# A change to a kernel

A Trainium2 kernel in raw Bass. Each change is traced through the code before it is run; then its result is given, and at the end why.

## The inputs

From the reference program:

~~~python
kernel_name = 'mk_gnn_resnorm_d4_gnn_r64_8df693'
~~~

The reference program's inputs, by name, type and shape:

~~~text
x: float32 [100000, 64]
src: int32 [25000]
dst: int32 [25000]
edge_attr_16: float32 [25000, 16]
edge_weight: float32 [25000]
L0_gnn_W1: float32 [64, 80]
L0_gnn_W2: float32 [64, 64]
L0_gnn_attn: float32 [128]
L0_gnn_bias: float32 [64]
L1_gnn_W_phys: float32 [64, 64]
L1_gnn_W_neur: float32 [64, 64]
L1_gnn_att_w: float32 [128]
L1_gnn_channel_fusion: float32 []
L1_gnn_mlp_w1: float32 [128, 64]
L1_gnn_mlp_b1: float32 [128]
L1_gnn_mlp_w2: float32 [64, 128]
L1_gnn_mlp_b2: float32 [64]
L1_gnn_ln1_g: float32 [64]
L1_gnn_ln1_b: float32 [64]
L1_gnn_ln2_g: float32 [64]
L1_gnn_ln2_b: float32 [64]
L2_gnn_W: float32 [64, 64]
L2_gnn_b: float32 [64]
~~~

## The kernel

This version passes the check below. Parts that the changes do not touch are left out, as marked.

~~~python
import concourse.bass as bass
from concourse import mybir
from contextlib import ExitStack
fp32 = mybir.dt.float32
i32 = mybir.dt.int32
ALU = mybir.AluOpType
ACT = mybir.ActivationFunctionType
AX = mybir.AxisListType
def gnn_resnorm_kernel(nc, x, src, dst, edge_attr, edge_weight, W1, W2, attn, bias0, W_phys, W_neur, att_w,
                       fusion, mlp_w1, mlp_b1, mlp_w2, mlp_b2, ln1_g, ln1_b, ln2_g, ln2_b, L2_W, L2_b, out):
    N, D = x.shape
    E, DE = edge_attr.shape
    HID = mlp_w1.shape[0]
    P = 125
    TC = E // P
    GC = 8
    NG = TC // GC
    Q = GC // 2
    EW = Q * P
    QB = TC // 2
    GE = GC * P
    NB = 1024
    NBLK = -(-N // NB)
    RW = 136
    NL = 3
# ... lines 26 to 34 left out
    GROUPS = range(NG)
    def dram(name, shape):
        return nc.dram_tensor(name, shape, fp32).ap()
# ... lines 38 to 45 left out
    with ctx:
# ... lines 47 to 49 left out
        def S(name):
            if name not in names:
                names[name] = ctx.enter_context(nc.semaphore(name))
            return names[name]
# ... lines 54 to 57 left out
        rdst, rsrc, rmisc = rr[:, :, 0:D], rr[:, :, D:2 * D], rr[:, :, 2 * D:RW]
# ... lines 59 to 64 left out
        msg = [wk[:, 2 * GE + 1024 * j:2 * GE + 1024 * j + 1024] for j in range(2)]
        rec = [wk[:, 2 * GE + 2048 + GC * RW * j:2 * GE + 2048 + GC * RW * (j + 1)] for j in range(2)]
        w_ = [wk[:, 512 * j:512 * j + 512] for j in range(12)]
        LANES = range(NL)
        b_x1, b_h, b_s = ([sb(f"{n}{l}", [128, 512]) for l in LANES] for n in ("b_x1", "b_h", "b_s"))
        b_gl = [sb(f"b_gl{l}", [128, 1024]) for l in LANES]
        e_a, e_b, e_c, e_d, q_a, q_b = (sb(n, [128, 512]) for n in ("e_a", "e_b", "e_c", "e_d", "q_a", "q_b"))
        ring = [e_b, e_c, e_d]
# ... lines 73 to 91 left out
        src_i, dst_i, dpos_i, rank_i, sfin_i = (sb(n, [128, TC], i32) for n in ("src_i", "dst_i", "dpos_i", "rank_i", "sfin_i"))
        spos_i, fidx_i, dps_i = src_i, dst_i, dpos_i
# ... lines 94 to 104 left out
        sdot, vsum, rs_c = (sb(n, [P, 2, GC]) for n in ("sdot", "vsum", "rs_c"))
        r5c = sb("r5c", [P, TC])
        r6c = r5c
# ... lines 108 to 123 left out
        e0, e1 = bank(6), bank(7)
        def col(v, n=128):
            return vec[0:n, v:v + 1]
        def bc(a, d):
            return a.unsqueeze(2).broadcast_to((a.shape[0], a.shape[1], d))
        def t3(a, c=GC):
            return a.rearrange("p (c d) -> p c d", c=c)
        def row8(r):
            return rowc[0:P, r, :].unsqueeze(1).broadcast_to((P, GC, D))
        def grp(a, g):
            return a[:, g * GC:g * GC + GC]
        def play(*programs):
            at = [(next(p), j) for j, p in enumerate(programs)]
            live = {j: t for t, j in at if t is not None}
            while live:
                j = min(live, key=lambda k: (live[k], k))
                t = next(programs[j], None)
                if t is None:
# ... lines 142 to 150 stand in the diff
                name, eng, us, *rest = part.split()
                mark = {c: [r[1:] for r in rest if r[0] == c] for c in "+-<"}
                prev = mark["<"][0].split(",") if mark["<"] else [steps[-1][0]] if steps else []
                steps.append((name, eng, float(us), mark["+"], mark["-"], [(key, p, 0.0) for p in prev] + list(deps.get(name, ()))))
# ... lines 155 to 172 stand in the diff
        for m in range(2):
            unit(("sm", m), 0, "add dve .5;t pe .8 +e0;copy dve .45 -e0;max dve .75;" + HOPS_ + ";wt pe 2 +e0 +e1;wc dve 1.6 -e0 -e1" +
                 (";wt2 pe 1.2 +e1;wc2 dve 1.4 -e1" if m else ""),
# ... lines 176 to 189 stand in the diff
            layer, g = n // NG, n % NG
            two = None if n < 2 else ("dst", n - NG - 2) if NG + 2 <= n < 2 * NG + 2 else ("main", n - 2)
            done = "a" if two and two[0] == "dst" else "sum"
            deps = {k: list(v) for k, v in deps.items()}
            if two:
                after = list(after) + [(two, done, 0)]
                deps.setdefault("same", []).append((two, done, EDGES_IN))
            if layer != 1:
                one = ("main", n - 1)
                if g:
# ... lines 200 to 263 stand in the diff
            in_turn("main", layer * NG, layer * NG + NG)
# ... lines 265 to 270 stand in the diff
        uses = {"e0": [], "e1": []}
        held = []
        on = {}
        def use(b, t):
            return sorted(uses[b]).index(t)
# ... lines 276 to 285 left out
        def make_plan():
            free = dict(START)
            spare = {"e0": START["pe"], "e1": START["pe"]}
            lane_free, x_free, last, lane_of = [START["pe"] for _ in LANES], [-1e9 for _ in LANES], [None for _ in LANES], {}
            end, at_, jobs = {}, {k: {} for k in order}, [[] for _ in LANES]
            on.update({k: {} for k in order})
            left, then, ready = {}, {}, {}
# ... lines 293 to 330 left out
            while any(opened.values()):
                best = None
                for eng, steps_ in opened.items():
# ... lines 334 to 337 left out
                    wait = max(GRACE, SAME_TABLE) if eng == "act" else GRACE
# ... lines 339 to 343 left out
                _, engs, us, takes, gives, _ = units[key]["steps"][name]
                on[key][name] = eng
                if "|" not in engs:
                    us = us * slow(eng, t) + switch(eng, name)
                if eng == "act":
                    table[0] = TABLES.get(name, table[0])
# ... lines 350 to 356 stand in the diff
                end[key, name] = done + .1
                for r in takes:
                    if r == "lane":
# ... lines 360 to 396 left out
        at, jobs = make_plan()
# ... lines 398 to 406 left out
        def ringed(n):
            return S(f"ringed{n % 3}"), 128 * (n // 3 + 1)
        steps = [0]
# ... lines 410 to 832 left out
            nc.vector.tensor_copy(grp(score, g), e0[0:P, 0:GC]).then_inc(S("e0_free"), 1)
# ... lines 834 to 912 left out
            nc.vector.tensor_reduce(vsum[:, 1, :], t3(q_a[0:P, :]), AX.X, ALU.add).then_inc(S("src_var"), 1)
# ... lines 914 to 943 left out
        def prep_dve(dve, t, k, vc):
            step = [0]
            def own(ins):
                step[0] = stepped(ins)
            def ready():
                dve.wait_ge(S("dve_step"), step[0])
# ... lines 950 to 970 left out
            nc.vector.tensor_copy(vc[0:P + 2, :], e0[0:P + 2, 0:TC]).then_inc(S("e0_free"), 1)
# ... lines 972 to 990 left out
            nc.vector.tensor_copy(rflags[:, 0:2, :].rearrange("d f c -> d (f c)"), e0[0:D, 0:2 * TC]).then_inc(S("e0_free"), 1)
# ... lines 992 to 1019 left out
        def softmax_pe(pe, t, m):
# ... lines 1021 to 1028 left out
            for j, (step, arrays) in enumerate((("wt", (m1, m2)),) if m == 0 else (("wt", (m1, m2)), ("wt2", (m1, m2)))):
# ... lines 1030 to 1032 left out
                if j == 0:
                    pe.wait_ge(S("e0_free"), use("e0", t[step]))
# ... lines 1035 to 1045 left out
        def softmax_dve(dve, t, m):
            step = [0]
            def own(ins):
                step[0] = stepped(ins)
                dve.wait_ge(S("dve_step"), step[0])
            def rowscan(k, flags, start, op0, op1):
# ... lines 1052 to 1059 left out
                dve.wait_ge(S("e1_free"), use("e1", t[f"hop{k % 4}a"]) + 1)
                dve.drain().then_inc(S("hop_rows"), 1)
# ... lines 1062 to 1067 stand in the diff
            settled(dve)
            nc.vector.tensor_tensor(score[:, :], score[:, :], r5c[:, :], ALU.add).then_inc(S("scored"), 1)
            yield t["copy"]
            dve.wait_ge(S("sm_scores_ps"), m + 1)
            nc.vector.tensor_copy(sc_b, e0[0:QB, 0:2 * P]).then_inc(S("e0_free"), 1)
            yield t["max"]
            dve.wait_ge(S("e0_free"), use("e0", t["t"]) + 1)
# ... lines 1075 to 1082 left out
            dve.wait_ge(S("e1_free"), use("e1", t["hop0b"]) + 1)
# ... lines 1084 to 1142 left out
            nc.vector.tensor_copy(alpha[:, 1, :], e0[0:P, 0:TC]).then_inc(S("e0_free"), 1)
# ... lines 1144 to 1262 left out
        def main2_dve(dve, n, t):
            g = n - 2 * NG
            yield t["msg"]
            message(dve, n, rdst, disd, g)
            yield t["same"]
            same_of(dve, n, vcs, g)
            a = rdst[0:P, GC * g:GC * g + GC, :]
            yield t["cen"]
            nc.vector.tensor_tensor(a, a, row8(R_C2), ALU.add).then_inc(S("dst_centred"), 1)
            yield t["var"]
            dve.wait_ge(S("dst_sq"), NG + g + 1)
            nc.vector.tensor_reduce(vsum[:, 0, :], t3(e_d[0:P, :]), AX.X, ALU.add).then_inc(S("dst_var"), 1)
            yield t["nrm"]
            dve.wait_ge(S("dst_rstd"), NG + g + 1)
            k = stepped(nc.vector.reciprocal(sdot[:, 0, :], rs_c[:, 0, :]))
            nc.vector.tensor_tensor(a, a, bc(rs_c[:, 0, :], D), ALU.mult).then_inc(S("x3_none"), 1)
            dve.wait_ge(S("dve_step"), k)
            nc.vector.tensor_tensor(grp(r6c, g), sdot[:, 0, :], grp(r6c, g), ALU.mult)
            yield t["out"]
            dve.wait_ge(S("agg_rows"), n - NG + 1)
            dve.wait_ge(*gathered(2, g))
            uu = t3((q_a, q_b)[g % 2][0:P, :])
            nc.vector.tensor_tensor(uu, t3(e1[0:P, :]), rsrc[0:P, GC * g:GC * g + GC, :], ALU.add).then_inc(S("e1_free"), 1)
            dve.wait_ge(S("e1_free"), use("e1", t["rows"]) + 1)
            nc.vector.tensor_tensor(uu, uu, row8(R_C2), ALU.add).then_inc(S("src_centred"), 1)
            yield t["v"]
            dve.wait_ge(S("src_sq"), NG + g + 1)
            nc.vector.tensor_reduce(vsum[:, 1, :], t3(ring[g % 2][0:P, :]), AX.X, ALU.add).then_inc(S("src_var"), 1)
            yield t["fin"]
            dve.wait_ge(S("src_rstd"), NG + g + 1)
            nc.vector.tensor_tensor(rsrc[0:P, GC * g:GC * g + GC, :], uu, bc(rs_c[:, 1, :], D), ALU.mult).then_inc(S("x3_src"), 1)
        def main2_act(act, n, t):
# ... lines 1295 to 1299 left out
            nc.scalar.activation(t3(e_d[0:P, :]), rdst[0:P, GC * g:GC * g + GC, :], ACT.Square).then_inc(S("dst_sq"), 1)
# ... lines 1301 to 1309 left out
            nc.scalar.activation(ring[g % 2][0:P, :], (q_a, q_b)[g % 2][0:P, :], ACT.Square).then_inc(S("src_sq"), 1)
            yield t["rs"]
            act.wait_ge(S("src_var"), NG + g + 1)
            nc.scalar.activation(rs_c[:, 1, :], vsum[:, 1, :], ACT.Abs_reciprocal_sqrt, bias=col(EPSV, P),
                                 scale=1.0 / D).then_inc(S("src_rstd"), 1)
        def main2_sp(sp, n, t):
            g = n - 2 * NG
# ... lines 1317 to 1329 stand in the diff
            yield t["msg"]
            message(dve, n, rdst, rmisc[0:P, :, 0], g)
            yield t["same"]
            same_of(dve, n, vcs, g)
            yield t["out"]
            dve.wait_ge(S("agg_rows"), n - NG + 1)
            uu = t3((q_a, q_b)[g % 2][0:P, :])
# ... lines 1337 to 1353 stand in the diff
                                 scale=1.0 / D).then_inc(S("src_rstd"), 1)
# ... lines 1355 to 1361 stand in the diff
            return a[o:o + 2 * FLAT].rearrange("(f p l) -> p f l", f=4, l=128)
        def f3(a):
# ... lines 1364 to 1367 left out
        def ix_hop_pe(pe, t, k, a):
            yield t
            pe.wait_ge(S("ix_swap"), k + 1)
            pe.wait_ge(S("e1_free"), use("e1", t))
# ... lines 1372 to 1383 left out
        def index_sp(sp):
# ... lines 1385 to 1387 left out
            sp.dma_start(sfl.bitcast(i32)[0:full, :], src[0:full * 256].rearrange("(p f) -> p f", f=256)).then_inc(S("ix_in"), 16)
            sp.dma_start(sfl.bitcast(i32)[full:full + 1, 0:E - full * 256], src[full * 256:E].rearrange("(o f) -> o f", o=1)).then_inc(
# ... lines 1390 to 1393 left out
            sp.dma_start(d[:, 0:128], dst[0:FLAT // 2].rearrange("(p f) -> p f", f=128)).then_inc(S("ix_in"), 16)
            sp.dma_start(d[0:rows_, 128:256], dst[FLAT // 2:FLAT // 2 + rows_ * 128].rearrange("(p f) -> p f", f=128)).then_inc(
                S("ix_in"), 16)
            sp.dma_start(d[rows_:rows_ + 1, 128:128 + over - rows_ * 128],
                         dst[FLAT // 2 + rows_ * 128:E].rearrange("(o f) -> o f", o=1)).then_inc(S("ix_in"), 16)
            sp.dma_start(sc_b.bitcast(i32).rearrange("q (h p) -> q h p", h=2), src.rearrange("(h q p) -> q h p", h=2, q=QB)).then_inc(
# ... lines 1400 to 1410 stand in the diff
            yield IX["join"] - 3
            sp.wait_ge(S("list_st"), 64)
            sp.dma_start(f3(w_[5][:, 256:512]), flat(slist, 1)).then_inc(S("ix_b"), 16)
# ... lines 1414 to 1420 stand in the diff
            yield IX["keys"] + 4
            sp.wait_ge(S("keys_st"), 48)
# ... lines 1423 to 1437 stand in the diff
            yield at["sm", 1]["add"] - 15
            sp.dma_start(br3(ew_b), edge_weight.rearrange("(h q p) -> q h p", h=2, q=QB)).then_inc(S("ew_in"), 16)
        def index_dve(dve):
            clk, step = [IX["sort1"]], [0]
# ... lines 1442 to 1450 left out
            def ready():
                dve.wait_ge(S("dve_step"), step[0])
# ... lines 1453 to 1461 left out
            def cp(o, a):
                ready()
                own(nc.vector.tensor_copy(o, a))
# ... lines 1465 to 1473 left out
            def sort(a, b, tmp, dt):
                yield tick(dt)
                ts(b, a, sgn[:, 0:1], None, ALU.mult)
                a, b = b, a
                for lg in range(1, 9):
                    for s in range(lg - 1, -1, -1):
                        yield from stage(a, b, 1 << s, dt, s == lg - 1)
                        a, b = b, a
                for m in range(7):
                    yield tick(dt)
                    ts(b, a, sgn[:, m + 1:m + 2], None, ALU.mult)
                    a, b = b, a
                    for bit in range(m, 4, -1):
                        d = 1 << bit
                        yield tick(2 * dt)
                        ready()
                        for q in range(0, 128, 2 * d):
                            nc.vector.tensor_copy(tmp[q:q + d, :], a[q + d:q + 2 * d, :])
                            ins = nc.vector.tensor_scalar(tmp[q + d:q + 2 * d, :], a[q:q + d, :], -1.0, None, ALU.mult)
                        own(ins)
                        yield tick(dt)
                        stt(b, a, sgn[:, 3 + bit:4 + bit], tmp, ALU.mult, ALU.min)
                        yield tick(dt)
                        ts(a, b, sgn[:, 3 + bit:4 + bit], None, ALU.mult)
                    yield tick(dt)
                    ready()
                    own(nc.vector.transpose(b, a))
                    a, b = b, a
                    for bit in range(min(m, 4), -1, -1):
                        yield from stage(a, b, 1 << bit, dt)
                        a, b = b, a
                    yield tick(dt)
                    ready()
                    own(nc.vector.transpose(b, a))
                    a, b = b, a
                    for s in range(7, -1, -1):
                        yield from stage(a, b, 1 << s, dt)
                        a, b = b, a
                return a
# ... lines 1513 to 1523 left out
            def undo_stage(a, b, j, m, done=None):
# ... lines 1525 to 1536 left out
                if done:
                    ready()
                    nc.vector.nop().then_inc(S(done), 1)
# ... lines 1540 to 1564 left out
            ts(gi, sf, float(HALF), None, ALU.is_ge)
# ... lines 1566 to 1572 stand in the diff
            yield tick(0.5)
            ts(ei, bits, FLAT - 1, None, ALU.bitwise_and)
            cp(w_[11][:, 256:512], ei)
# ... lines 1576 to 1586 left out
            ts(kf, kf, -1.0, HALF - 1.0, ALU.mult, ALU.add)
# ... lines 1588 to 1594 stand in the diff
            ts(a[:, 0:256], dfl.bitcast(i32), 2.0, None, ALU.mult)
# ... lines 1596 to 1600 left out
            for hop, h in ((0, "h1"), (1, "h2")):
                yield until(h)
                for j in (64, 32, 16, 8, 4, 2, 1):
                    first, last = j == 64, j == 1
                    if first:
# ... lines 1606 to 1608 left out
                        dve.wait_ge(S("e1_free"), use("e1", IX[h]) + 1)
                        a, b = b, a
                    yield from join_stage(a, b, j, level, "ix_swap" if last and hop == 0 else None)
                    a, b, level = b, a, level + 1
            yield until("keys")
# ... lines 1614 to 1620 stand in the diff
                    v = lambda y: f3(y)[:, f, ::-1] if back else f3(y)[:, f, :]
                    ins = nc.vector.tensor_tensor_scan(v(o), ones, v(data), start, ALU.mult, op)
                own(ins)
            def whole(k, o, back, op):
# ... lines 1625 to 1639 left out
                nc.vector.nop().then_inc(S("e1_free"), 1)
                nc.vector.nop().then_inc(S("hop_rows"), 1)
# ... lines 1642 to 1646 left out
                nc.vector.nop().then_inc(S("e1_free"), 1)
# ... lines 1648 to 1716 left out
            for hop, h in ((2, "h3"), (3, "h4")):
                for j in (1, 2, 4, 8, 16, 32, 64):
                    first, last = j == 1 and hop == 3, j == 64
                    if first:
# ... lines 1721 to 1724 left out
                        dve.wait_ge(S("e1_free"), use("e1", IX["h3"]) + 1)
# ... lines 1726 to 1732 left out
            dve.wait_ge(S("e1_free"), use("e1", IX["h4"]) + 1)
# ... lines 1734 to 1738 left out
            nc.vector.nop().then_inc(S("masks_free"), 1)
# ... lines 1740 to 1743 left out
            cp(w_[0], wi)
            yield tick(1.2)
# ... lines 1746 to 1752 stand in the diff
            yield tick(0.6)
            k2 = pair[0].bitcast(i32)
            ts(w_[3][:, 0:256].bitcast(i32), W[:, 256:512], FLAT - 1, None, ALU.bitwise_and)
            stt(k2[:, 0:256], ei, 15, w_[3][:, 0:256].bitcast(i32), ALU.logical_shift_left, ALU.bitwise_or)
            yield tick(0.6)
            yield from address(w_[3], X["io"], w_[9], w_[2], 256)
# ... lines 1759 to 1775 stand in the diff
                loads = ((m1, q_dpos), (m2, q_rank), (sc_b, q_spos), (q_a[0:QB, 0:2 * P], q_ddeg))
            else:
                loads = ((q_a[0:QB, 0:2 * P], q_dps), (q_a[0:QB, 2 * P:4 * P], q_sdeg))
# ... lines 1779 to 1785 left out
        def prep2_dve(dve, t, k):
            step = [0]
            def own(ins):
                step[0] = stepped(ins)
                dve.wait_ge(S("dve_step"), step[0])
            deg, rs, fin = (q_a[0:QB, 0:2 * P], q_b[0:QB, 0:2 * P], q_a[0:QB, 2 * P:4 * P]) if k == 0 else (None, None, q_b[0:QB, 0:2 * P])
            yield t["a"]
            dve.wait_ge(S("prep2_in"), (64, 96)[k])
            if k == 0:
                nc.vector.tensor_scalar(rs, deg, 1.0, None, ALU.max).then_inc(S("prep2_deg"), 1)
# ... lines 1796 to 1811 left out
                nc.vector.tensor_copy(rank_i[0:P, :], e0[0:P, TC:2 * TC]).then_inc(S("e0_free"), 1)
# ... lines 1813 to 1816 left out
                nc.vector.tensor_copy(diss[:, :], e0[0:P, TC:2 * TC]).then_inc(S("e0_free"), 1)
# ... lines 1818 to 1821 left out
            nc.vector.tensor_copy((fidx_f, sfin_i)[k][0:P, :], e0[0:P, 0:TC]).then_inc(S("e0_free"), 1)
            dve.drain().then_inc(S("prep2_done"), 1)
        def prep2_pe(pe, t, k):
            fin = (q_a[0:QB, 2 * P:4 * P], q_b[0:QB, 0:2 * P])[k]
# ... lines 1826 to 1856 left out
        MAIN = ([(g, at["main", g]) for g in GROUPS], [(n, at["main", n]) for n in range(2 * NG, 3 * NG)],
# ... lines 1858 to 1872 left out
        def setup_loads(act):
            act.wait_ge(S("cleared"), 1)
            n = 0
            def get(o, a):
                nonlocal n
                act.dma_start(o, a).then_inc(S("loaded"), 16)
                n += 16
# ... lines 1880 to 1950 left out
        def signs_dve(dve):
            step = [0]
            def own(ins):
                step[0] = stepped(ins)
                dve.wait_ge(S("dve_step"), step[0])
# ... lines 1956 to 1960 left out
            own(ins)
# ... lines 1962 to 1968 stand in the diff
            sp_programs += [lists_sp(sp, t0, k, (dlist, slist)[k]) for k, t0 in LISTS]
# ... lines 1970 to 1972 left out
            sp_programs += [carry_sp(sp, at["lay", layer], layer) for layer in range(4)]
            sp_programs += [edges_sp(sp, n, dlist if n < 2 * NG else slist, t0) for n, t0 in EDGES]
# ... lines 1975 to 1984 stand in the diff
            pool.wait_ge(S("pool_c"), 1)
# ... lines 1986 to 1991 left out
            def at(ap):
                return bass.IndirectOffsetOnAxis(ap=ap, axis=0)
            def gather(o, tab, ix, s, rows_n=None):
                kw = {} if rows_n is None else dict(bounds_check=rows_n - 1, oob_is_err=False)
                pool.indirect_dma_start(out=o, out_offset=None, in_=tab, in_offset=at(ix), **kw).then_inc(s, 16)
            def scatter(tab, rows_n, ix, a, s):
                pool.indirect_dma_start(out=tab, out_offset=at(ix), in_=a, in_offset=None, bounds_check=rows_n - 1,
                                        oob_is_err=False).then_inc(s, 16)
            pool.wait_ge(S("src_ready"), 1)
            pool.sem_inc(S("pool_turn"))
            for g in GROUPS:
                if g >= 2:
                    pool.wait_ge(*gathered(0, g - 2))
                    pool.sem_inc(S("pool_turn"))
# ... lines 2006 to 2008 left out
            pool.sem_inc(S("pool_turn"))
# ... lines 2010 to 2022 left out
            for g in GROUPS:
                if g >= 3:
                    pool.wait_ge(*ringed(g - 3))
                    pool.wait_ge(S("xs_sum"), g - 2)
                    pool.sem_inc(S("pool_turn"))
                for k in range(GC):
                    gather(ring[g % 3][:, D * k:D * k + D], x0tab, dpos_i[:, GC * g + k:GC * g + k + 1], ringed(g)[0])
            for g in GROUPS:
# ... lines 2031 to 2033 left out
                pool.sem_inc(S("pool_turn"))
# ... lines 2035 to 2037 left out
            for g in GROUPS:
                pool.wait_ge(S(f"r_in{g // 5}"), 160)
                pool.wait_ge(*gathered(2, g - 2))
                pool.sem_inc(S("pool_turn"))
# ... lines 2042 to 2046 left out
            for g in GROUPS:
                pool.wait_ge(*gathered(3, g - 2))
                pool.sem_inc(S("pool_turn"))
                for b in range(GC * g, GC * g + GC):
# ... lines 2051 to 2063 stand in the diff
            pe_programs += [prep_pe(pe, at["prep", k], k, (vcd, vcs)[k]) for k in range(2)]
            pe_programs += lanes(pe, dense_pe, src_pe, dst_pe)
# ... lines 2066 to 2084 left out
        def _(dve):
# ... lines 2086 to 2108 left out
            dve_programs = [srcix_dve(dve), signs_dve(dve), setup_dve(dve), index_dve(dve)]
# ... lines 2110 to 2113 left out
            dve_programs += [carry_dve(dve, at["lay", layer], layer) for layer in range(4)]
            dve_programs += [prep2_dve(dve, at["prep2", k], k) for k in range(2)]
# ... lines 2116 to 2123 stand in the diff
        'L1_gnn_mlp_w2', 'L1_gnn_mlp_b2', 'L1_gnn_ln1_g', 'L1_gnn_ln1_b', 'L1_gnn_ln2_g', 'L1_gnn_ln2_b', 'L2_gnn_W',
        'L2_gnn_b']
def kernel(**inputs):
# ... lines 2127 to 2132 left out
    for name in _INS:
# ... lines 2134 to 2137 left out
        args.append(nc.dram_tensor(f"in_{name}_dram", a.shape, _mybir.dt.from_np(a.dtype), kind="ExternalInput").ap())
    shape = inputs["x"].shape
    args.append(nc.dram_tensor("out_0_dram", shape, _mybir.dt.float32, kind="ExternalOutput").ap())
# ... lines 2141 to 2143 left out
~~~

## The check

Each version is built for the chip and then run in the instruction-level simulator with its race detector on. The run must end, and the outputs must be finite and agree with the reference within bounds. A version can fail by a data race, a semaphore race, a deadlock, NaN or inf, wrong values, a read of memory that it has not written, or a refusal by the build. The simulator fills memory that was never written with NaN and refuses most reads of bytes that still belong to an earlier tile.

## Change 1, to the kernel above

~~~diff
--- before.py
+++ after.py
@@ -142,9 +142,11 @@
                     del live[j]
                 else:
                     live[j] = t
-        IX = dict(sort1=62, join=247, h1=254, h2=270, keys=286, cb=300, la=314, fb=328, nb=342, eb=356, derive=370, undo=402,
-                  h3=418, h4=436, out=446, pack=453, sort2=462, end=690)
+        IX = dict(sort1=62, join=232, h1=239, h2=254, keys=269, cb=281, la=293, fb=305, nb=317, eb=329, derive=341, undo=368,
+                  h3=384, h4=402, out=410, pack=416, sort2=424, end=602)
         units, order = {}, []
+        STAGED = 3
+        FINAL = [("only", g) for g in GROUPS] + [("src", g) for g in GROUPS]
         def unit(key, rank, text, after=(), **deps):
             steps = []
             for part in text.split(";"):
@@ -155,18 +157,20 @@
             steps[0][5].extend(after)
             units[key] = dict(rank=rank, steps={s_[0]: s_ for s_ in steps})
             order.append(key)
-        MLP = ("w1 pe 1.3;gelu act 1.1;w2 pe 2.1;sq3 act .7;j3 pe 1.2;r3 act .7;mt dve .75;d pe 1.2;v dve .75;sq4 act .65;"
-               "j4 pe 1.2;r4 act .7{};x2 dve .7;")
+        MLP = ("w1 pe 1.15;gelu act 1.1;w2 pe 2.1;sq3 act .7;j3 pe 1.13;r3 act .7;mt dve .75;d pe 1.13;v dve .75;sq4 act .63;"
+               "j4 pe 1.13;r4 act .7{};x2 dve .7;")
         LAST_MLP = MLP.format(" -lane")
         MLP = MLP.format("")
         LANDED, STORED, EDGES_IN = 1.8, 4.5, 5.0
+        unit(("packed", 0), 0, f"t sp {IX['sort2'] + 8}")
+        unit(("ordered", 0), 0, f"t sp {IX['end'] - IX['sort2']}", [(("packed", 0), "t", 0)])
         for g in GROUPS:
-            unit(("u1", g), 0, "t pool 12.2", [(("u1", g - 1), "t", 0)] if g else ())
-            unit(("u2", g), 0, "t pool 12.2", [(("u2", g - 1) if g else ("u1", NG - 1), "t", 0)])
+            unit(("u1", g), 0, "t pool 10.5", [(("u1", g - 1), "t", 0)] if g else ())
+            unit(("u2", g), 0, "t pool 10.7", [(("u2", g - 1) if g else ("u1", NG - 1), "t", 0)])
             p = [(("l0", g - 1), k, 0) for k in ("f", "fl", "s")] if g else [None] * 3
-            unit(("l0", g), 2, "xt pe .5 +e0;xc act .6 -e0;et pe .4 +e0;ec act .35 -e0;f pe 2.2 +e1;fc act .6 -e1;fl dve .75;"
-                 "s pe 1 +e0;out dve .2 -e0", [(("u1", g), "t", LANDED)], **(dict(xc=p[:1], fc=p[1:2], fl=p[2:]) if g else {}))
-            unit(("l0d", g), 2, "a dve .75;b dve 1.45", [(("u2", g), "t", LANDED)] + ([(("l0d", g - 1), "b", 0)] if g else []))
+            unit(("l0", g), 2, "xt pe .68 +e0;xc act .6 -e0;et pe .4 +e0;ec act .3 -e0;f pe 2.05 +e1;fc act .6 -e1;fl dve .7;"
+                 "s pe 1.1 +e0;out dve .2 -e0", [(("u1", g), "t", LANDED)], **(dict(xc=p[:1], fc=p[1:2], fl=p[2:]) if g else {}))
+            unit(("l0d", g), 2, "a dve .7;b dve 1.41", [(("u2", g), "t", LANDED)] + ([(("l0d", g - 1), "b", 0)] if g else []))
         HOPS_ = ";".join("hop{0} dve {1};hop{0}a pe .7 +e1;hop{0}s dve .8 -e1;hop{0}b pe .4 +e1;hop{0}c dve {2} -e1".format(k, h, c)
                          if k != 2 else "exp act .5;sum dve .75;hop2 dve .2;hop2a pe .7 +e1;hop2s dve .8 -e1;hop2b pe .4 +e1;hop2c dve 2.4 -e1"
                          for k, h, c in ((0, .2, 2.2), (1, .2, 1.9), (2, .2, 2.4), (3, .2, 4.8)))
@@ -176,14 +180,14 @@
                  [(("l0", g), "out", 0) for g in GROUPS] + [(("l0d", g), "b", 0) for g in GROUPS] if m == 0 else
                  [(("src", g), "h", 0) for g in GROUPS] + [(("xd1", g), "dot", 0) for g in GROUPS])
         def ends_unit(layer, after, **deps):
-            us = .3 * GC if layer == 1 else .27 * GC
+            us = .23 * GC
             both = " +e1" if layer == 1 else ""
             unit(("lay", layer), 0, ";".join(f"b{g} pe {us}" + (" +e0" + both if g == 0 else "") for g in GROUPS) +
                  ";scan dve {} -e0{};t pe 1 +e1;copy dve .5 -e1".format(4.5 if layer == 1 else 2.3, both.replace("+", "-")), after, **deps)
         ends_unit(0, [(("sm", 0), "wc", 0)])
         CARRIED = 3.5
         MAIN_A = "msg dve .7;same dve 1.2;"
-        MAIN_B = "sum pe 1.8 +e0;copy act .6 -e0;rows pe 1.1 +e1;"
+        MAIN_B = "sum pe 1.4 +e0;copy act .6 -e0;rows pe 1.2 +e1;"
         PREP2 = "a dve 1.8;rs act .5;b dve .5;p pe 2.4 +e0 +e1;c dve 1.6 -e0 -e1;q pe .5 +e0;d dve .4 -e0"
         def sums_unit(n, text, after, **deps):
             before_ = {0: ("main", n - 2), 1: ("dst", n - NG - 2), 2: ("main", n - 2), 3: ("main", n - 2)}
@@ -200,64 +204,69 @@
                     deps.setdefault("copy", []).append((one, "rows", 0))
             unit(("dst", g) if layer == 1 else ("main", n), 1, text, after, **deps)
         for g in GROUPS:
-            sums_unit(g, MAIN_A + MAIN_B + "out dve .75 -e1;add dve .75", [(("lay", 0), "copy", CARRIED if g == 0 else 0)],
+            sums_unit(g, MAIN_A + MAIN_B + "out dve .75 -e1;add dve .75", [(("lay", 0), "copy", CARRIED if g == 0 else 0), (("packed", 0), "t", 0)],
                       **(dict(out=[(("main", g - 2), "out", STORED)]) if g >= 2 else {}))
-        unit(("prep2", 0), 1, PREP2, [(("lay", 0), "copy", 4.0)], a=[])
+        unit(("prep2", 0), 1, PREP2, [(("lay", 0), "copy", 4.0), (("ordered", 0), "t", 4.0)], a=[])
         for g in GROUPS:
             unit(("xd1", g), 2, "a dve 1.4;sq act .65;var dve .7;rs act .3;mul dve .7;dot dve 1.45",
                  [(("main", NG - 1 if g == 0 else g), "add", 0), (("prep2", 0), "d", 0)] + ([(("xd1", g - 1), "dot", 0)] if g else []))
-            unit(("u3", g), 0, "t pool 12.2", [(("u3", g - 1), "t", 0)] + ([(("x1s", g - 3), "add", 0)] if g >= 3 else []) if g else
+            unit(("u3", g), 0, "t pool 10.5", [(("u3", g - 1), "t", 0)] + ([(("x1s", g - 3), "add", 0)] if g >= 3 else []) if g else
                  [(("u2", NG - 1), "t", 0), (("prep2", 0), "d", 1)] + [(("main", n), "out", STORED) for n in (NG - 2, NG - 1)])
             unit(("x1s", g), 1, "add dve .7;cen dve 1.4;sq act .65;var dve .7;rs act .3;mul dve .7",
                  [(("u3", g), "t", LANDED)] + ([(("x1s", g - 1), "mul", 0)] if g else []))
-            unit(("src", g), 1, "t pe .5 +lane;x act 1.2;s pe 2.2;r act .7;h dve .9;" + LAST_MLP + "rows pe .5;out act|dve .7",
+            unit(("src", g), 1, "t pe .68 +lane;x act 1.06;s pe 2.05;r act .7;h dve .81;" + LAST_MLP + "rows pe .68;out act|dve .65",
                  [(("x1s", g), "mul", 0)])
         ends_unit(1, [(("sm", 1), "wc2", 0)])
         LISTED = "a dve 1.3;b dve .9;pa pe .7 +e0;h dve .9;pc dve .5 -e0;c dve .1;pb pe 2 +e0 +e1;f dve 1 -e0 -e1"
         unit(("prep", 1), 1, LISTED, [(("lay", 1), "scan", 4.5)])
         unit(("prep2", 1), 1, PREP2, [(("prep", 1), "f", 3.0)])
         for g in GROUPS:
-            sums_unit(NG + g, "msg dve 1.4;same dve 1.2;t pe .5 +lane;x act .6;a pe 2.2;ag act 1;o pe 1.2;g act .6;c pe 2.3;sq act .7;"
-                      "j pe 1.2;r act .7;h dve .75;" + LAST_MLP + "rows pe .5;out dve 1.3",
+            sums_unit(NG + g, "msg dve 1.3;same dve 1.2;t pe .68 +lane;x act .6;a pe 2.05;ag act 1;o pe 1.06;g act .6;c pe 2;sq act .6;"
+                      "j pe 1.13;r act .7;h dve .75;" + LAST_MLP + "rows pe .68;out dve 1.4",
                       [(("lay", 1), "copy", CARRIED if g == 0 else 0)] + [(("xd1", g), "mul", 0)],
                       **(dict(out=[(("u4", g - 2), "t", STORED)]) if g >= 2 else {}))
-            unit(("u4", g), 0, "t pool 12", [(("u4", g - 1) if g else ("u3", NG - 1), "t", 0), (("dst", g), "out", 0)])
+            unit(("u4", g), 0, "t pool 10.5", [(("u4", g - 1) if g else ("u3", NG - 1), "t", 0), (("dst", g), "out", 0)])
             unit(("rl", g), 0, "t sp 1.8", [(("rl", g - 1), "t", 0)] if g else [(("u4", NG - 1), "t", 2.5), (("prep2", 1), "d", 0)])
-            unit(("u5", g), 0, "t pool 12.6", [(("u5", g - 1), "t", 0) if g else (("u4", NG - 1), "t", STORED)] +
+            unit(("u5", g), 0, "t pool 11.2", [(("u5", g - 1), "t", 0) if g else (("u4", NG - 1), "t", STORED)] +
                  [(("rl", g // 5 * 5 + 4), "t", 3.5)])
         unit(("l2w", 0), 0, "t dve 2.2", [(("rl", NG - 1), "t", 3.5), (("prep2", 1), "d", 0)])
         ends_unit(2, [(("l2w", 0), "t", 0)])
         unit(("l3w", 0), 0, "t dve .8", [(("lay", 2), "scan", 0)])
         for g in GROUPS:
             n = 2 * NG + g
-            sums_unit(n, MAIN_A + "cen dve .75;sum pe 1.8 +e0 <same;sqd act .65 <cen;copy act .6 -e0 <sum;rows pe 1.1 +e1;var dve .7 <sqd;"
+            sums_unit(n, MAIN_A + "cen dve .75;sum pe 1.6 +e0 <same;sqd act .63 <cen;copy act .6 -e0 <sum;rows pe 1.5 +e1;var dve .7 <sqd;"
                       "rst act .6;nrm dve 1.4;out dve 1.4 -e1 <rows,nrm;sq act .65;v dve .7;rs act .3;fin dve .75",
                       [(("lay", 2), "copy", CARRIED if g == 0 else 0)], out=[(("u5", g), "t", LANDED)],
                       **({k: [(("main", n - 1), p, 0)] for k, p in (("sqd", "var"), ("rst", "nrm"), ("sq", "v"), ("rs", "fin"))} if g else {}))
-            unit(("u6", g), 0, "t pool 12.6", [(("u6", g - 1), "t", 0)] if g else
+            unit(("u6", g), 0, "t pool 10.8", [(("u6", g - 1), "t", 0)] if g else
                  [(("u5", NG - 1), "t", 0)] + [(("main", 3 * NG - 1), "fin", STORED)])
-            unit(("only", g), 1, "t dve .75", [(("u6", g), "t", LANDED)] + ([(("u7", g - 3), "t", 2.5)] if g >= 3 else []) +
-                 ([(("only", g - 1), "t", 0)] if g else []))
-            unit(("u7", g), 0, "t pool 12", [(("u7", g - 1), "t", 0) if g else (("u6", NG - 1), "t", 0), (("only", g), "t", 0)] +
-                 ([(("dense", NBLK - 1 - k), "out", STORED) for k in range(3)] if g == 0 else []))
+            if g < STAGED:
+                unit(("only", g), 1, "t dve .75", [(("u6", g), "t", LANDED)] + ([(("only", g - 1), "t", 0)] if g else []))
         ends_unit(3, [(("u6", 0), "t", LANDED), (("l3w", 0), "t", 0)], **{f"b{g}": [(("u6", g), "t", LANDED)] for g in GROUPS if g})
         for g in GROUPS:
             n = 3 * NG + g
-            ring_free = [(("u7", NG - 3 + g) if g < 3 else ("u8", g - 3), "t", 2.5)]
-            sums_unit(n, MAIN_A + MAIN_B + "out dve .75 -e1;sq act .65;v dve .7;rs act .3;fin dve .75",
-                      [(("lay", 3), "copy", CARRIED if g == 0 else 0), (("only", NG - 1), "t", 0)] +
-                      ([(("main", n - 2), "fin", 0)] if g >= 2 else []), sq=ring_free,
-                      **({k: [(("main", n - 1), p, 0)] for k, p in (("rs", "fin"),)} if g else {}))
-            unit(("u8", g), 0, "t pool 12", [(("u8", g - 1) if g else ("u7", NG - 1), "t", 0), (("main", n), "fin", 0)])
+            sums_unit(n, MAIN_A + MAIN_B + "out dve .75 -e1;sq act .65;v dve .7;rs act .3;fin dve .75" +
+                      (";own dve .75 <msg" if g >= STAGED else ""),
+                      [(("lay", 3), "copy", CARRIED if g == 0 else 0)] + ([(("main", n - 2), "fin", 0)] if g >= 2 else []),
+                      **({"rs": [(("main", n - 1), "fin", 0)], "sq": [(("main", n - 1), "v", 0)]} if g else {}))
+        for p, (kind, g) in enumerate(FINAL):
+            step = ("only", g), "t", 0
+            if kind == "src":
+                step = ("main", 3 * NG + g), "fin", 0
+            elif g >= STAGED:
+                step = ("main", 3 * NG + g), "own", 0
+            unit(("final", p), 0, "t pool 10.6", [(("final", p - 1) if p else ("u6", NG - 1), "t", 0), step] +
+                 ([(("dense", NBLK - 1 - k), "out", STORED) for k in range(NL)] if p == 0 else []))
         for n in range(NBLK):
-            unit(("dense", n), 2, "t pe .5 +lane;u act|dve .75;c pe 1.2;sq act .6;j pe 1.2;r act 1.3;h dve 1.45;" + MLP +
-                 "sq5 act .75;j5 pe 1.2;r5 act .7 -lane;o dve .75;rows pe .5;out act|dve .7", [(("dense", n - 1), "t", 0)] if n else ())
+            unit(("dense", n), 2, "t pe .68 +lane;u act|dve .7;c pe 1.13;sq act .6;j pe 1.13;r act 1.27;h dve 1.35;" + MLP +
+                 "sq5 act .72;j5 pe 1.13;r5 act .7 -lane;o dve .75;rows pe .68;out act|dve .65", [(("dense", n - 1), "t", 0)] if n else ())
         def in_turn(kind, first, last, only=None):
             for n in range(first + 1, last):
                 steps, prev = units[kind, n]["steps"], units[kind, n - 1]["steps"]
                 for name in only or steps:
-                    steps[name][5].append(((kind, n - 1), name, 0))
-        for kind in ("l0", "l0d", "xd1", "x1s", "only"):
+                    if name in prev:
+                        steps[name][5].append(((kind, n - 1), name, 0))
+        for kind in ("l0", "l0d", "xd1", "x1s"):
             in_turn(kind, 0, NG)
         in_turn("dst", 0, NG, ("msg", "same", "a", "out"))
         for layer in (0, 2, 3):
@@ -265,6 +274,7 @@
         BUSY = ((IX["sort1"], IX["join"], 2.4), (IX["join"], IX["sort2"], 1.8), (IX["sort2"], IX["end"], 2.2))
         TABLES = {"gelu": 1, "g": 1, "exp": 2, "r": 3, "r3": 3, "r4": 3, "r5": 3, "rs": 3, "rst": 3}
         START = dict(pe=44.0, act=44.0, dve=44.0, pool=16.0, sp=0.0)
+        OVERLAP = dict(pe=.27, act=.1, dve=.08)
         GRACE, X_IN, SAME_TABLE = .1, 6.0, 0.0
         HOLD = ((("u3", 0, "t"), ("src", 0, "t")), (("lay", 1, "b10"), ("dst", 2, "t")))
         HOLD = [((a[0:2], a[2]), (z[0:2], z[2])) for a, z in HOLD]
@@ -350,7 +360,7 @@
                 for e in engs.split("|"):
                     opened[e].remove((key, name))
                 done = t + us
-                free[eng] = done
+                free[eng] = t + max(us - OVERLAP.get(eng, 0.0), .6 * us)
                 while t in at_[key].values():
                     t += 1e-6
                 at_[key][name] = t
@@ -1062,6 +1072,7 @@
             yield t["add"]
             dve.wait_ge(S("src_scores" if m else "l0_s"), NG)
             if m == 0:
+                dve.wait_ge(S("e0_free"), use("e0", at["l0", NG - 1]["s"]) + 1)
                 dve.wait_ge(S("prep_ps"), 2)
                 nc.vector.tensor_scalar(prow[:, 0, :], rflags[0:1, CW, :], 1.0, -NEG, ALU.subtract, ALU.mult)
                 nc.vector.tensor_scalar(prow[:, 1, :], rflags[0:1, CWN, :], 1.0, -NEG, ALU.subtract, ALU.mult)
@@ -1317,13 +1328,18 @@
             yield t["fin"] + 1
             sp.wait_ge(S("x3_src"), g + 1)
             in_two(sp, table3(x3tab, g), rsrc[0:P, GC * g:GC * g + GC, :], S("x3_st"))
+        def staged(g):
+            return (e_b[:, :], e_c[:, :], rec[1][:, 512:1024])[g]
         def only_dve(dve, t, g):
             yield t["t"]
             dve.wait_ge(*gathered(3, g))
             dve.wait_ge(S("x3_none"), g + 1)
-            dve.wait_ge(*ringed(NG + g - 3))
-            nc.vector.tensor_tensor(t3(ring[(NG + g) % 3][0:P, :]), rdst[0:P, GC * g:GC * g + GC, :], bc(grp(r6c, g), D),
-                                    ALU.mult).then_inc(S("final_rows"), 1)
+            nc.vector.tensor_tensor(t3(staged(g)[0:P, :]), rdst[0:P, GC * g:GC * g + GC, :], bc(grp(r6c, g), D),
+                                    ALU.mult).then_inc(S("only_rows"), 1)
+        def own_dve(dve, t, g):
+            a = rdst[0:P, GC * g:GC * g + GC, :]
+            yield t["own"]
+            nc.vector.tensor_tensor(a, a, bc(grp(r6c, g), D), ALU.mult).then_inc(S("only_rows"), 1)
         def main3_dve(dve, n, t):
             g = n - 3 * NG
             slot = NG + g
@@ -1337,17 +1353,17 @@
             nc.vector.tensor_tensor(uu, t3(e1[0:P, :]), rsrc[0:P, GC * g:GC * g + GC, :], ALU.add).then_inc(S("e1_free"), 1)
             yield t["v"]
             dve.wait_ge(S("src_sq"), NG + slot + 1)
-            nc.vector.tensor_reduce(vsum[:, 1, :], t3(ring[(NG + slot) % 3][0:P, :]), AX.X, ALU.add).then_inc(S("src_var"), 1)
+            nc.vector.tensor_reduce(vsum[:, 1, :], t3(e_d[0:P, :]), AX.X, ALU.add).then_inc(S("src_var"), 1)
             yield t["fin"]
             dve.wait_ge(S("src_rstd"), NG + slot + 1)
-            nc.vector.tensor_tensor(t3(ring[(NG + slot) % 3][0:P, :]), uu, bc(rs_c[:, 1, :], D), ALU.mult).then_inc(S("final_rows"), 1)
+            nc.vector.tensor_tensor(rsrc[0:P, GC * g:GC * g + GC, :], uu, bc(rs_c[:, 1, :], D), ALU.mult).then_inc(S("src_rows"), 1)
         def main3_act(act, n, t):
             g = n - 3 * NG
             slot = NG + g
             yield t["sq"]
             act.wait_ge(S("e1_free"), use("e1", t["rows"]) + 1)
-            act.wait_ge(*ringed(NG + slot - 3))
-            nc.scalar.activation(ring[(NG + slot) % 3][0:P, :], (q_a, q_b)[g % 2][0:P, :], ACT.Square).then_inc(S("src_sq"), 1)
+            act.wait_ge(S("src_var"), NG + slot)
+            nc.scalar.activation(e_d[0:P, :], (q_a, q_b)[g % 2][0:P, :], ACT.Square).then_inc(S("src_sq"), 1)
             yield t["rs"]
             act.wait_ge(S("src_var"), NG + slot + 1)
             nc.scalar.activation(rs_c[:, 1, :], vsum[:, 1, :], ACT.Abs_reciprocal_sqrt, bias=col(EPSV, P),
@@ -1355,7 +1371,7 @@
         ix_tile = {n: w_[j] for j, n in enumerate(("isb", "kp", "kn", "cb", "ka", "la", "fb", "nb", "eb", "t", "io", "es"))}
         sfl, dfl, eio = w_[0][:, 0:256], w_[1][:, 0:256], w_[9][:, 0:256].bitcast(i32)
         srt = [w_[2][:, 0:256], w_[2][:, 256:512], w_[3][:, 0:256]]
-        pair = [w_[5], w_[6], w_[7]]
+        pair = [w_[11], w_[9], w_[10]]
         def flat(a, o=0):
             return a[o:o + FLAT].rearrange("(f p l) -> p f l", f=2, l=128)
         def flat4(a, o=0):
@@ -1400,11 +1416,11 @@
                 S("src_in"), 16)
             sp.dma_start(br3(q_b[0:QB, 0:2 * P]), edge_weight.rearrange("(h q p) -> q h p", h=2, q=QB)).then_inc(S("src_in"), 16)
             yield 2
-            sp.wait_ge(S("dlist_made"), 1)
+            sp.wait_ge(S("lists_made"), 1)
             sp.dma_start(flat(dlist, 1), f3(w_[4][:, 0:256])).then_inc(S("list_st"), 16)
             sp.dma_start(dlist[0:1].rearrange("(o f) -> o f", o=1), neg2[:, 0:1]).then_inc(S("list_st"), 16)
             yield IX["join"] - 6
-            sp.wait_ge(S("slist_made"), 1)
+            sp.wait_ge(S("lists_made"), 2)
             sp.dma_start(slist[1:1 + FLAT].rearrange("(p f) -> p f", f=256), w_[0][:, 0:256]).then_inc(S("list_st"), 16)
             sp.dma_start(slist[0:1].rearrange("(o f) -> o f", o=1), neg2[:, 0:1]).then_inc(S("list_st"), 16)
             sp.dma_start(elist.rearrange("(p f) -> p f", f=256), w_[11][:, 256:512]).then_inc(S("elist_st"), 16)
@@ -1414,7 +1430,7 @@
             sp.wait_ge(S("elist_st"), 16)
             sp.dma_start(f3(w_[11][:, 0:256]), flat(elist)).then_inc(S("ix_b"), 16)
             yield IX["keys"] + 1
-            sp.wait_ge(S("keys_made"), 1)
+            sp.wait_ge(S("index_made"), 1)
             sp.dma_start(flat4(klist, 1), f3(ix_tile["ka"])).then_inc(S("keys_st"), 16)
             for o in (0, 2 * FLAT + 1):
                 sp.dma_start(klist[o:o + 1].rearrange("(o f) -> o f", o=1), neg2[:, 1:2]).then_inc(S("keys_st"), 16)
@@ -1423,15 +1439,19 @@
             sp.dma_start(f3(ix_tile["kp"]), flat4(klist, 0)).then_inc(S("keys_in"), 16)
             sp.dma_start(f3(ix_tile["kn"]), flat4(klist, 2)).then_inc(S("keys_in"), 16)
             yield IX["out"] + 5
-            sp.wait_ge(S("unpacked"), 1)
+            sp.wait_ge(S("index_made"), 2)
             for j, t in enumerate((q_spos, q_dps)):
                 sp.dma_start(flat(t), f3(w_[0][:, 256 * j:256 * j + 256])).then_inc(S("q_st"), 16)
             for j, t in enumerate((q_ddeg, q_sdeg)):
                 sp.dma_start(flat(t), f3(w_[1][:, 256 * j:256 * j + 256])).then_inc(S("q_st"), 16)
+            yield IX["sort2"] + 4
+            sp.wait_ge(S("index_made"), 3)
+            sp.wait_ge(S("q_st"), 64)
+            sp.sem_inc(S("index_out"), 1)
             yield IX["end"] + 1
-            sp.wait_ge(S("ordered"), 1)
+            sp.wait_ge(S("index_made"), 4)
             for j, t in enumerate((q_dpos, q_rank)):
-                sp.dma_start(t.rearrange("(p f) -> p f", f=256), w_[4][:, 256 * j:256 * j + 256]).then_inc(S("q_st"), 16)
+                sp.dma_start(t.rearrange("(p f) -> p f", f=256), w_[10][:, 256 * j:256 * j + 256]).then_inc(S("q_st"), 16)
             yield IX["end"] + 3
             sp.wait_ge(S("q_st"), 96)
             sp.sem_inc(S("index_out"), 1)
@@ -1566,7 +1586,7 @@
             yield tick(1)
             stt(key, ki, 15, eio, ALU.logical_shift_left, ALU.bitwise_or)
             stt(key, gi, 31, key, ALU.logical_shift_left, ALU.bitwise_or)
-            s1 = yield from sort(srt[0], srt[1], srt[2], 1.05)
+            s1 = yield from sort(srt[0], srt[1], srt[2], 0.95)
             bits = s1.bitcast(i32)
             ei, ki, gi = (w_[j][:, 0:256].bitcast(i32) for j in (5, 6, 7))
             kf, gf = w_[8][:, 0:256], w_[8][:, 256:512]
@@ -1588,7 +1608,7 @@
             yield tick(1)
             tt(w_[0][:, 0:256], gf, kf, ALU.add)
             ready()
-            nc.vector.nop().then_inc(S("slist_made"), 1)
+            nc.vector.nop().then_inc(S("lists_made"), 1)
             a, b = JOIN
             yield until("join")
             dve.wait_ge(S("ix_b"), 32)
@@ -1614,7 +1634,7 @@
             X = ix_tile
             assert a is X["ka"]
             ready()
-            nc.vector.nop().then_inc(S("keys_made"), 1)
+            nc.vector.nop().then_inc(S("index_made"), 1)
             def scan(o, data, back, op, start=0.0):
                 ready()
                 for f in range(4):
@@ -1746,7 +1766,7 @@
             ts(w_[7].bitcast(i32), W, 15, FLAT - 1, ALU.logical_shift_right, ALU.bitwise_and)
             cp(w_[1], w_[7].bitcast(i32))
             ready()
-            nc.vector.nop().then_inc(S("unpacked"), 1)
+            nc.vector.nop().then_inc(S("index_made"), 1)
             yield until("pack")
             ei = w_[8][:, 0:256].bitcast(i32)
             ts(ei, X["es"][:, 0:256], float(KEY2), None, ALU.add)
@@ -1759,17 +1779,19 @@
             cp(w_[2][:, 0:256].bitcast(i32), w_[3][:, 0:256])
             yield tick(0.6)
             stt(k2[:, 256:512], ei, 15, w_[2][:, 0:256].bitcast(i32), ALU.logical_shift_left, ALU.bitwise_or)
+            ready()
+            nc.vector.nop().then_inc(S("index_made"), 1)
             yield until("sort2")
-            s2 = yield from sort(pair[0], pair[1], pair[2], 1.31)
+            s2 = yield from sort(pair[0], pair[1], pair[2], 1.0)
             yield tick(0.6)
             ts(w_[8].bitcast(i32), s2.bitcast(i32), FLAT - 1, None, ALU.bitwise_and)
-            cp(w_[4], w_[8].bitcast(i32))
+            cp(w_[10], w_[8].bitcast(i32))
             ready()
             yield until("end")
-            nc.vector.nop().then_inc(S("ordered"), 1)
+            nc.vector.nop().then_inc(S("index_made"), 1)
         def prep2_sp(sp, t, k):
             yield t["a"] - 3
-            sp.wait_ge(S("index_out"), 1)
+            sp.wait_ge(S("index_out"), 2)
             sp.wait_ge(S("carry_fb"), k + 1)
             if k == 0:
                 sp.wait_ge(S("sm_weights_ps"), 1)
@@ -1962,7 +1984,7 @@
             own(nc.vector.tensor_scalar(sgn[:, 0:10], bio[:, 0:10], -2.0, 1.0, ALU.mult, ALU.add))
             yield 6
             dve.wait_ge(S("ix_in"), 80)
-            nc.vector.tensor_copy(w_[4][:, 0:256], dfl.bitcast(i32)).then_inc(S("dlist_made"), 1)
+            nc.vector.tensor_copy(w_[4][:, 0:256], dfl.bitcast(i32)).then_inc(S("lists_made"), 1)
         @block.sync
         def _(sp):
             sp_programs = [index_sp(sp), setup_sp(sp)]
@@ -1975,10 +1997,9 @@
             sp_programs += [main0_sp(sp, n, t0) for n, t0 in MAIN[0]] + [main2_sp(sp, n, t0) for n, t0 in MAIN[1]]
             sp_programs += [rload_sp(sp, at["rl", g], g) for g in GROUPS]
             play(*sp_programs)
-            for k in range(3):
-                sp.wait_ge(*ringed(3 * NG - 1 - k))
             for l in LANES:
                 sp.wait_ge(S(f"rows_st{l}"), 16 * before(l, len(lane_jobs[l]), dense=1, src=1))
+            sp.wait_ge(S("final_st"), 256 * NG)
         @block.gpsimd
         def _(pool):
             nc.gpsimd.memset(ident[:, :], 1.0).then_inc(S("pool_c"), 1)
@@ -2051,13 +2072,16 @@
                     gather(rdst[:, b, :], x3tab, spos_i[:, b:b + 1], gathered(3, g)[0], E)
             for l in LANES:
                 pool.wait_ge(S(f"rows_st{l}"), 16 * before(l, len(lane_jobs[l]), dense=1, src=1))
-            for n in range(2 * NG):
-                pool.wait_ge(S("final_rows"), n + 1)
+            for kind, g in FINAL:
+                pool.wait_ge(S("only_rows" if kind == "only" else "src_rows"), g + 1)
                 pool.sem_inc(S("pool_turn"))
-                ix = (fidx_i, sfin_i)[n // NG]
                 for k in range(GC):
-                    b = GC * (n % NG) + k
-                    scatter(out, N, ix[:, b:b + 1], ring[(NG + n) % 3][:, D * k:D * k + D], ringed(NG + n)[0])
+                    b = GC * g + k
+                    if kind == "src":
+                        rows, ix = rsrc[:, b, :], sfin_i
+                    else:
+                        rows, ix = rdst[:, b, :] if g >= STAGED else staged(g)[:, D * k:D * k + D], fidx_i
+                    scatter(out, N, ix[:, b:b + 1], rows, S("final_st"))
         @block.tensor
         def _(pe):
             pe_programs = [srcix_pe(pe), setup_pe(pe), index_pe(pe)]
@@ -2116,8 +2140,9 @@
             dve_programs += [main0_dve(dve, n, t0) for n, t0 in MAIN[0]]
             dve_programs += [xd1_dve(dve, at["xd1", g], g) for g in GROUPS] + [x1s_dve(dve, at["x1s", g], g) for g in GROUPS]
             dve_programs += [l2w_dve(dve, at["l2w", 0]), l3w_dve(dve, at["l3w", 0])]
-            dve_programs += [main2_dve(dve, n, t0) for n, t0 in MAIN[1]] + [only_dve(dve, at["only", g], g) for g in GROUPS]
+            dve_programs += [main2_dve(dve, n, t0) for n, t0 in MAIN[1]] + [only_dve(dve, at["only", g], g) for g in range(STAGED)]
             dve_programs += [main3_dve(dve, n, t0) for n, t0 in MAIN[2]]
+            dve_programs += [own_dve(dve, t0, n - 3 * NG) for n, t0 in MAIN[2] if n - 3 * NG >= STAGED]
             play(*dve_programs)
 _INS = ['x', 'src', 'dst', 'edge_attr_16', 'edge_weight', 'L0_gnn_W1', 'L0_gnn_W2', 'L0_gnn_attn', 'L0_gnn_bias',
         'L1_gnn_W_phys', 'L1_gnn_W_neur', 'L1_gnn_att_w', 'L1_gnn_channel_fusion', 'L1_gnn_mlp_w1', 'L1_gnn_mlp_b1',
~~~

### Trace

1. Hunks in order.
- `IX` times shrink. `STAGED = 3` and `FINAL` are added.
- Planner costs change. New units are `packed`, `ordered` and `final`; `u7` and `u8` go. `only` exists for g < 3, and an `own` step is added for g ≥ 3.
- `in_turn` skips absent names and drops "only".
- `OVERLAP` alters `free[eng]`.
- `softmax_dve` gains an `e0_free` wait.
- `only_dve` writes `staged(g)` (e_b, e_c, part of rec[1]). `own_dve` scales rdst in place.
- `main3` squares go to e_d and `fin` writes rsrc.
- `pair` moves from w_[5..7] to w_[11], w_[9], w_[10].
- `dlist_made`/`slist_made` become `lists_made`; `keys_made`/`unpacked`/`ordered` become `index_made`.
- `index_out` now reaches 2.
- The pool scatters from rsrc, rdst and staged onto `final_st`. SP waits for 256*NG.

2. `lists_made`: can a wait be met by the wrong increment? The first is the DVE `tensor_copy` in `signs_dve` (near time 6); the second is a nop after `ready()` after sort1, which starts at 62. Both are on one engine in this order. SP waits 1, stores w_[4], then waits 2 and stores w_[0]. No ambiguity.

3. `index_made`: the DVE nops come at keys (1), unpacked (2), end of pack (3) and end (4), each after `ready()`. SP waits 1, 2, 3, 4 in that order. The third is followed by `q_st` ≥ 64, which is four stores of 16, and the last two stores are issued only afterwards, so 64 means those four. Then 96 gives the second `index_out`. `prep2_sp` waits for 2, so q_dpos and q_rank have landed. Counts agree.

4. Does the moved `pair` destroy something still needed? `ix_tile` puts "t" on w_[9], "io" on w_[10] and "es" on w_[11]. `ts(ei, X["es"][:, 0:256], ...)` reads es into w_[8] before `stt(k2[:, 0:256], ...)` writes w_[11]; the second stt reuses ei and does not reread es. `address(w_[3], X["io"], w_[9], w_[2], 256)` reads io and uses w_[9] as scratch, none of it in w_[11]. W's location is left out; its last printed read precedes the first k2 write. Sort begins with `ts(b, a, ...)` into w_[9], and tmp is w_[10]; both are dead by then.

5. End of the sort: s2 is w_[11] or w_[9], since a and b alternate and tmp never becomes the result. `ts(w_[8], s2)` then `cp(w_[10], w_[8])` overwrite only w_[8] and tmp. SP stores w_[10][:, 0:256] and [256:512] after `index_made` 4. Consistent.

6. Main layer 0 may now run during sort2. Do their bytes meet? GE = 1000, so msg[0] is columns 2000..3024, msg[1] 3024..4048, rec[0] 4048..5136 and rec[1] 5136..6224. The sort's live tiles are w_[8] 4096..4608, w_[9] 4608..5120, w_[10] 5120..5632 and w_[11] 5632..6144. All lie above 4048, hence outside msg and the 0..2000 area. They do lie in rec, so a layer 0 use of rec would collide. The body of `main0_dve` is left out. The printed plan ties a two-deep buffer released by the pool to the `dst` units (`("u4", g - 2)`), and those follow `xd1`, which follows `prep2`, which waits `index_out` 2. Nothing printed puts rec in layer 0.

7. The new softmax wait: `out` of l0 ends with `tensor_copy(grp(score, g), e0...)` incrementing `e0_free`. The add reads score. `use("e0", at["l0", NG-1]["s"]) + 1` counts that bank release; "s" takes e0 and "out" gives it. The plan puts `add` after every l0 `out`, so the awaited instruction is ahead on the same queue. No cycle.

8. `only_dve` targets. e_b and e_c were last used in layer 2, as the square written by ACT and read by DVE at `v`. Gathers of u6 follow x3 stores of all groups in the plan, and `gathered(3, g)` is awaited. The DVE reads precede the `fin` whose `x3_src` increments those x3 stores await, so the `gathered(3, g)` wait covers them, and ACT's writes were awaited by `src_sq`. staged(2) is columns 5648..6160; rec was last scattered in u4, before u5 and u6 on the pool. No other layer 3 user is printed.

9. Removed `only` for g ≥ 3 also removed its `gathered(3, g)` wait on DVE. Who orders the gather into rdst before `message(dve, n, rdst, ...)` and `own`? The plan makes `b{g}` of layer 3 follow `u6` g, and `scan` on DVE gives back the e0 taken by those PE steps, before main's first msg. So DVE's order with the gather comes through PE's completion of every b. The wait lines inside the ends program and `message` are left out; the dependency list supports this but does not print the wait.

10. `own`: for g = 3 it follows msg on DVE. Readers of rdst group 3 are PE's b3, finished before `scan`, and msg, earlier on DVE, which no wait in `own_dve` covers. `only_rows`: only 0, 1, 2 chain by plan, then own 3, 4, ... through `in_turn`. Can own 3 precede only 2? No explicit edge exists, but only 2 becomes ready at u6 2, far before lay 3 ends after u6 NG-1. Order holds in any sensible plan.

11. main3 squares in e_d: for g = 0, `src_var` ≥ 2*NG, since slot = NG. x1s supplies NG and main2 supplies NG, so this is main2's last `v`, which comes after its `var` reads of e_d on DVE. For g = 1 the wait is 2*NG + 1, main3 `v` 0, the last reader. The last trip is alike. Earlier readers of e_d are all ordered.

12. `fin` writes rsrc. Earlier readers are `out` on DVE and the x3 store DMA. The x3 gathers that DVE follows come after those stores in the plan, with the exact pool waits left out. vsum and rs_c: could `v` of n overwrite vsum before `rs` of n-1? The plan makes both `sq` n and `rs` n-1 wait for `v` n-1. `sq` n also needs rows n (1.2), which can start only after `out` n-1 gives back e1, and out n (.75); `rs` n-1 is ready about 1.4 after that `out`. The margin exists but is not a wait. `rs` n after `fin` n-1 is likewise a plan edge. Both sit in the unchanged steps as well, so this remains a small risk of the new timing.

13. Final scatters: the pool waits `only_rows` or `src_rows` g+1, then 8 scatters read rdst, staged or rsrc. Nobody writes those afterwards, so dropping the ring's back pressure opens no reuse. 2*NG groups × 8 × 16 = 256*NG, the value SP awaits. `final_st` has only that full-count wait, which no partial fill can satisfy. Dense stores to `out` are awaited through `rows_st` first. DVE and ACT no longer wait on the pool here, so no cycle. Distinctness of the target rows rests on index contents, which the change leaves alone.

14. Names: `own` exists exactly where `own_dve` is built (g ≥ 3); `at["only", g]` is used for range(3); `main` n-1 lacking `own` is covered by `if name in prev`. `staged` is defined before the pool block. The local `at` in the pool block does not reach the softmax.

15. Weighing: no fault follows from the printed lines. Residual risks are a possible race on rec in layer 0, on vsum timing, or through the gather wait dropped in step 9. The riskiest new access is msg and `own` on rdst for g ≥ 3, closed by `b{g}` after `("u6", g)` and the DVE `scan`. The forecast is a pass; if wrong, a data race is likeliest.

Verdict before the run: it passes the check (chance of passing: 74 in 100).

### Result

The version failed with a data race.

~~~text
RaceCondition: Single-core race (core 0)
WRITE(vsum) without proper synchronization with prior op READ(vsum) which is Activation instruction #1968, but this WRITE is only synchronized with Activation instructions through #1966.
Prior Instruction I-18841 : ACT Activation wait:S[src_var]>=57 out=[dt.float32@rs_c_set+8:[[16, 125], [1, 8]]] in=[dt.float32@vsum_set+8:[[16, 125], [1, 8]], dt.float32@vec_set+9:[[20, 125], [1, 1]], 0.015625, 0] func=ActivationFunctionType.Abs_reciprocal_sqrt  update:S[src_rstd]++1
Current Instruction I-24377 : DVE TensorReduce wait:S[src_sq]>=58 out=[dt.float32@vsum_set+8:[[16, 125], [1, 8]]] in=[dt.float32@e_d_set:[[512, 125], [64, 8], [1, 64]]] op=AluOpType.add axis=AxisListType.X  update:S[src_var]++1
~~~

## Trying a fix

Step 12 found this hazard. The ACT read waiting for `src_var` at 57 is `rs` of one layer 3 group; the DVE write waiting for `src_sq` at 58 is `v` of the next. That count proves ACT only through #1966, while `rs` is #1968. A repair must put `fin` before the next `v` and make `v` wait for `src_rstd`.

~~~diff
--- before.py
+++ after.py
@@ -249,5 +249,5 @@
                       (";own dve .75 <msg" if g >= STAGED else ""),
                       [(("lay", 3), "copy", CARRIED if g == 0 else 0)] + ([(("main", n - 2), "fin", 0)] if g >= 2 else []),
-                      **({"rs": [(("main", n - 1), "fin", 0)], "sq": [(("main", n - 1), "v", 0)]} if g else {}))
+                      **({k: [(("main", n - 1), p, 0)] for k, p in (("rs", "fin"), ("sq", "v"), ("v", "fin"))} if g else {}))
         for p, (kind, g) in enumerate(FINAL):
             step = ("only", g), "t", 0
@@ -1283,4 +1283,5 @@
             yield t["var"]
             dve.wait_ge(S("dst_sq"), NG + g + 1)
+            dve.wait_ge(S("dst_rstd"), NG + g)
             nc.vector.tensor_reduce(vsum[:, 0, :], t3(e_d[0:P, :]), AX.X, ALU.add).then_inc(S("dst_var"), 1)
             yield t["nrm"]
@@ -1299,4 +1300,5 @@
             yield t["v"]
             dve.wait_ge(S("src_sq"), NG + g + 1)
+            dve.wait_ge(S("src_rstd"), NG + g)
             nc.vector.tensor_reduce(vsum[:, 1, :], t3(ring[g % 2][0:P, :]), AX.X, ALU.add).then_inc(S("src_var"), 1)
             yield t["fin"]
@@ -1354,4 +1356,5 @@
             yield t["v"]
             dve.wait_ge(S("src_sq"), NG + slot + 1)
+            dve.wait_ge(S("src_rstd"), NG + slot)
             nc.vector.tensor_reduce(vsum[:, 1, :], t3(e_d[0:P, :]), AX.X, ALU.add).then_inc(S("src_var"), 1)
             yield t["fin"]
~~~

In layer 3 each `v` now follows the previous `fin` on the DVE queue, so `vsum` has been read by `rs`, and `rs_c` by `fin`, before the next pair. The plan edge keeps the new wait free of a cycle. The layer 2 waits name counts reached before those reductions if the run there was properly ordered. The main risks are a second race in the replanned end of layer 3, or one in the final scatters, which the first fault hid. Chance of passing: 80 in 100.

The patched version passed the check.

The run confirms that the race is gone and that no second fault stops the check; the patched version was not run on a chip. The patch cures the fault. "A repair must put `fin` before the next `v`" is too strong: `rs` only has to come first, and the `src_rstd` wait alone names its count. With the plan edge in place, the new layer 3 wait repeats the count that the previous `fin` has already awaited on DVE, so the run does not tell the two halves apart. The freedom to issue `v` before that `fin` is given up. The run does not show that the layer 2 waits were needed. The printed lines of `rs` in layer 2 hold no wait on the previous `fin`, which reads `rs_c`; the lines of `main2_act` before `sq` are partly left out, so that pair is not settled here.

## Why change 1 failed

The rule behind the message: an overwrite by another engine needs a semaphore path from the last read. The Trainium skill agrees that engines synchronize only through semaphores, so a chip could read a half-overwritten `vsum` (not run). Before the change `sq` waited `ringed(NG + slot - 3)`, planned behind a 12 µs scatter per group, so `rs` g-1 likely stood before `sq` g on ACT. The change removed that pacing.

The trace in hindsight. Step 12 reached the right pair and then let it go: "The margin exists but is not a wait." Times in the plan choose an issue order; they do not order ACT's read against DVE's write. The margin also left out any queueing on ACT. In this plan `rs` g-1, #1968, stood behind `sq` g, since the wait for `sq` g proved ACT only through #1966. "Both sit in the unchanged steps as well" is false as reassurance: the diff replaces the `ringed` wait of `sq` by `act.wait_ge(S("src_var"), NG + slot)`, so the old pacing was gone. Asking which semaphore `v` awaits that follows `rs` of g-1 would have found none: `src_sq` is enough only if ACT issues `rs` g-1 before `sq` g, and the `src_rstd` wait in `fin` g-1 helps only if DVE issues that `fin` before `v` g.

The same step's other worry, `rs` overwriting `rs_c` before the previous `fin` has read it, rested on a plan edge alone. In the patched version the new edge puts that `fin` before `v` g on DVE within layer 3, and `rs` g waits for the `src_var` count that `v` g gives.

Step 15 listed the `vsum` timing as residual and still forecast a pass. Its "no fault follows from the printed lines" is false: the printed waits of `v`, `sq` and `rs` leave this pair unordered unless the plan's issue order on ACT or DVE happens to close it, and the riskiest access was this one, not `own` on `rdst`.

To carry over. When a change removes a buffer-ring wait that also paced a loop, list each scratch tile that the loop reuses. For every overwrite by another engine, require a wait, at the overwrite or earlier on the writer's queue, for a semaphore that the last reader increments or whose increment is ordered after that read. An edge or margin in a planner's timing is not such a wait, though an edge may fix the order of two instructions on one queue, the earlier of which holds the wait.
